# A change to a kernel

A Trainium2 kernel in raw Bass. Each change is traced through the code before it is run; then its result is given, and at the end why.

## The inputs

The reference program's inputs, by name, type and shape:

~~~text
L0_attn_a_x: float32 [2, 1024, 512]
L0_attn_a_w_qkv: float32 [1536, 512]
L0_attn_a_w_out: float32 [512, 512]
L0_attn_b_in_proj_w: float32 [2320, 512]
L0_attn_b_conv_w: float32 [1280, 1, 4]
L0_attn_b_conv_b: float32 [1280]
L0_attn_b_A_log: float32 [16]
L0_attn_b_D: float32 [16]
L0_attn_b_dt_bias: float32 [16]
L0_attn_b_norm_w: float32 [1024]
L0_attn_b_out_proj_w: float32 [512, 1024]
L0_ffn_gate_w: float32 [8, 512]
L0_ffn_w1: float32 [8, 704, 512]
L0_ffn_w2: float32 [8, 512, 352]
~~~

## The kernel

This version passes the check below. Parts that the changes do not touch are left out, as marked.

~~~python
from contextlib import ExitStack, contextmanager
import concourse.bass as bass
from concourse import mybir
F32 = mybir.dt.float32
BF16 = mybir.dt.bfloat16
F32R = mybir.dt.float32r
I32 = mybir.dt.int32
U32 = mybir.dt.uint32
ALU = mybir.AluOpType
ACT = mybir.ActivationFunctionType
AX = mybir.AxisListType
P = 128
BATCH, SEQ, D = 2, 1024, 512
ROWS = BATCH * SEQ
# ... lines 15 to 17 left out
KD = D // P
EPS = 1e-5
NEG = -1e30
HEADS, HD = 16, 32
HG = P // HD
WIN = P
EXPERTS, TOPK, INTER = 8, 2, 352
KI = -(-INTER // P)
LAST_I = INTER - (KI - 1) * P
SLOTS = -(-(TOPK * ROWS + EXPERTS * (P - 1)) // (2 * P)) * 2
SPARE = P
W1E = KD * 2 * INTER
W2E = KI * D
INNER, STATE, MHEADS, MHD, TAPS = 1024, 128, 16, 64, 4
BLK = 64
# ... lines 33 to 35 left out
WIN_COLS = 2 * INNER + 2 * STATE + MHEADS
class Chain:
    def __init__(self, eng, sem, turn=0, per_turn=0):
        self.eng, self.sem, self.turn, self.per_turn, self.n = eng, sem, turn, per_turn, 0
# ... lines 40 to 48 left out
def cut(arena, at, *shape):
    n = 1
    for s in shape:
        n *= s
    v = arena[:, at:at + n]
    if len(shape) == 2:
        v = v.rearrange("p (a b) -> p a b", b=shape[1])
    if len(shape) == 3:
        v = v.rearrange("p (a b c) -> p a b c", b=shape[1], c=shape[2])
    return v, at + n
def spread(ap, axis, n):
    v = ap.unsqueeze(axis)
    shape = list(v.shape)
    shape[axis] = n
    return v.broadcast_to(shape)
@contextmanager
def stage_semaphores(nc, tag):
    taken = []
    def sem(name):
        taken.append(nc.alloc_semaphore(name=f"{tag}_{name}"))
        return taken[-1]
# ... lines 70 to 72 left out
class Core:
    def __init__(self, nc, ctx):
        self.nc, self.ctx = nc, ctx
        self.bank = [ctx.enter_context(nc.psum_tensor(f"bank{i}", [P, 512], F32)) for i in range(8)]
        def sb(name, shape, dt=F32):
            return ctx.enter_context(nc.sbuf_tensor(name, shape, dt))
        self.pool_dma = {tag: [ctx.enter_context(nc.semaphore(f"{tag}_{name}"))
                               for name in ("gathered0", "gathered1", "added")] for tag in ("moe_a", "moe_b")}
# ... lines 81 to 83 left out
        self.zero = sb("zero", [P, 8])
# ... lines 85 to 92 left out
        self.before = sb("before", [P, P], BF16)
# ... lines 94 to 99 left out
        self.gate = sb("gate", [P, KD, EXPERTS])
        self.logits = sb("logits", [P, TILES, EXPERTS])
        self.keep = sb("keep", [P, TURNS_PER_BATCH])
        left = (nc.sbuf_bytes_remaining - 64) // 4 // 8 * 8
        self.arena_offset = -(-nc.sbuf_base // 32) * 32
        self.arena = sb("arena", [P, left])
        self.left = left
        self.w1_at, self.w2_at = 0, EXPERTS * W1E
# ... lines 108 to 114 stand in the diff
        self.w1 = self.arena[:, 0:EXPERTS * W1E]
        self.w2 = self.arena[:, self.w2_at:self.work_at]
class Scoring:
    def __init__(self, core, sem, xn_rows, rows_at, at):
        self.core, self.nc = core, core.nc
        self.xn_out = xn_rows[0:ROWS].rearrange("(t p) d -> t p d", p=P)
        self.xn, rows_at = cut(core.arena, rows_at, D)
        self.xnT, _ = cut(core.arena, rows_at, KD, P)
        self.st, at = cut(core.arena, at, 6)
        self.mv, at = cut(core.arena, at, 2)
        self.var_eps, at = cut(core.arena, at, 1)
        self.rstd, at = cut(core.arena, at, 1)
# ... lines 127 to 139 left out
    def normalise(self, dve, n, x):
# ... lines 141 to 143 left out
        self.nc.vector.tensor_scalar(self.xn, x, self.mv[:, 0:1], self.rstd, ALU.subtract, ALU.mult)\
            .then_inc(self.xn_ready, 1)
    def store(self, sp, n):
        sp.wait_ge(self.xn_ready, n + 1)
        where = slice(n, n + 1) if isinstance(n, int) else bass.ds(n, 1)
        sp.dma_start(self.xn_out[where].rearrange("a p d -> p a d"), self.xn.unsqueeze(1)).then_inc(self.stored, 16)
    def turn(self, pe, n, bank):
        pe.wait_ge(self.xn_ready, n + 1)
        for k in range(KD):
            last = self.nc.tensor.transpose(bank[:, k * P:k * P + P], self.xn[:, k * P:k * P + P], self.core.ident[:])
        last.then_inc(self.turned, 1)
    def turned_out(self, act, n, bank):
        act.wait_ge(self.turned, n + 1)
        after(act, self.made, n)
        self.nc.scalar.activation(self.xnT, bank[:].rearrange("p (a b) -> p a b", b=P), ACT.Copy)\
            .then_inc(self.xnT_ready, 1)
    def product(self, pe, n, bank):
        pe.wait_ge(self.xnT_ready, n + 1)
        for k in range(KD):
            last = self.nc.tensor.matmul(bank[:, 0:EXPERTS], self.xnT[:, k], self.core.gate[:, k],
                                         start=(k == 0), stop=(k == KD - 1))
        last.then_inc(self.made, 1)
    def logits_out(self, dve, n, bank):
        dve.wait_ge(self.made, n + 1)
        self.nc.vector.nop(nofuse=True)
        where = slice(n, n + 1) if isinstance(n, int) else bass.ds(n, 1)
        self.nc.vector.tensor_copy(self.core.logits[:, where].rearrange("p t e -> p (t e)"), bank[:, 0:EXPERTS])\
            .then_inc(self.ready, 1)
def rounded(core, name, at, *shape):
    n = 1
    for s in shape:
        n *= s
    v = core.nc.alloc_sbuf_tensor_at(name, [P, n], F32R, offset=core.arena_offset + 4 * at).ap()
    return cut(v, 0, *shape)[0]
PASSES = ((0, 0), (1, 0), (0, 1))
def make_constants(core, spare_rows, w_qkv):
    nc = core.nc
    with stage_semaphores(nc, "const") as sem, ExitStack() as ctx:
# ... lines 182 to 185 left out
        def _(dve):
            for ap, value in ((core.zero, 0.0), (core.ident, 0.0), (core.identb, 0.0), (core.ones, 1.0),
# ... lines 188 to 192 left out
        def _(pool):
# ... lines 194 to 200 left out
            for b in range(2):
                rows = slice(b * BLK, (b + 1) * BLK)
                m = core.ssd_mask[rows]
                g(nc.gpsimd.affine_select(out=m, in_=m, compare_op=ALU.is_ge, fill=NEG, base=0,
                                          pattern=[[0, MHEADS // 2], [1, BLK]], channel_multiplier=-1))
                g(nc.gpsimd.affine_select(out=core.upto[rows], in_=core.ones[rows, 0:BLK], compare_op=ALU.is_ge,
# ... lines 207 to 230 left out
        def _(sp):
            sp.wait_ge(base_made, 1)
            for rows in spare_rows:
                sp.dma_start(rows, zero_rows).then_inc(zeroed, 16)
            sp.wait_ge(zeroed, 16 * len(spare_rows))
        @block.scalar
        def _(act):
            act.dma_start(core.wqkv, w_qkv).then_inc(core.w_qkv_in, 16)
def attention(core, x_in, x_out, xn_rows, w_out, gate, w1_dram, w2_dram, w2_tail):
    nc, bank = core.nc, core.bank
    arena, at = core.arena, core.att_work_at
    wqkv, wo = core.wqkv, core.wo
# ... lines 243 to 253 stand in the diff
    oT, at = cut(arena, at, KD, P)
    wv_high = rounded(core, "wv_high", at, KD, D)
    wv_parts = (wv_high, rounded(core, "wv_rest", core.att_at, KD, 3 * D)[:, :, 2 * D:3 * D])
    wo_parts = (rounded(core, "wo_high", at + KD * D, KD, D), rounded(core, "wo_rest", core.att_at + 3 * KD * D, KD, D))
    at += 2 * KD * D
# ... lines 259 to 261 left out
    xres, at = cut(arena, at, 2, D)
    st, at = cut(arena, at, 6)
    mv, at = cut(arena, at, 2)
    var_eps, at = cut(arena, at, 1)
    rstd, at = cut(arena, at, 1)
    nmax, at = cut(arena, at, HEADS)
    psum_p, at = cut(arena, at, HEADS)
    rinv, at = cut(arena, at, HEADS)
    scored_at = at
    score_banks = ((bank[2], bank[3]), (bank[4], bank[5]))
    with stage_semaphores(nc, "att") as sem, ExitStack() as ctx:
        x_loaded = [sem("x_loaded0"), sem("x_loaded1")]
        again_loaded = [sem("again_loaded0"), sem("again_loaded1")]
        experts_in, gate_in, w_out_in = sem("experts_in"), sem("gate_in"), sem("w_out_in")
        chains = [sem("chain_first"), sem("chain_loop"), sem("chain_last")]
        cleared = sem("cleared")
# ... lines 278 to 289 stand in the diff
        assert scored.end <= core.left, scored.end - core.left
        block = ctx.enter_context(nc.Block())
        @block.sync
        def _(sp):
            for par in range(2):
                sp.dma_start(x[:, par], x_in[par]).then_inc(x_loaded[par], 16)
            for par in range(2):
# ... lines 297 to 303 stand in the diff
                sp.wait_ge(added, t + 1)
                sp.dma_start(x_out[one(t)].rearrange("a p d -> p a d"), xo.unsqueeze(1)).then_inc(stored, 16)
            def load(t, par):
                sp.wait_ge(xn_ready, t - 1)
                sp.dma_start(x[:, par:par + 1], x_in[one(t)].rearrange("a p d -> p a d")).then_inc(x_loaded[par], 16)
# ... lines 309 to 320 left out
            for t in range(TILES - 4, TILES):
                store(t, t % 2)
                if t < TILES - 2:
                    load_again(t + 2, t % 2)
# ... lines 325 to 336 stand in the diff
                nc.gpsimd.tensor_tensor(rstd, var_eps, core.mhalf[:], ALU.pow).then_inc(rstd_ready, 1)
            def split(whole, parts, done, count):
                nc.gpsimd.tensor_copy(parts[0], whole).then_inc(done, 1)
                pool.wait_ge(done, count + 1)
                nc.gpsimd.tensor_tensor(parts[1], whole, parts[0], ALU.subtract).then_inc(done, 1)
# ... lines 342 to 370 left out
        def _(dve):
# ... lines 372 to 379 left out
            def normalise(n, par):
                dve.wait_ge(rstd_ready, n + 1)
                after(dve, x_turned, n)
                nc.vector.tensor_scalar(xn, x[:, par], mv[:, 0:1], rstd, ALU.subtract, ALU.mult).then_inc(xn_ready, 1)
# ... lines 384 to 390 stand in the diff
                    after(dve, probs_ready, 4 * t)
                for pair in range(2):
                    last = nc.vector.tensor_reduce(
                        nmax[:, HG * g + 2 * pair:HG * g + 2 * pair + 2],
# ... lines 395 to 403 left out
            def weights_out(t, g):
                heads = slice(HG * g, HG * g + HG)
# ... lines 406 to 408 left out
                nc.vector.tensor_tensor(probs[:, g % 2], probs[:, g % 2], spread(rinv[:, heads], 2, 2 * P), ALU.mult)\
# ... lines 410 to 415 left out
            def step(link, t, par, turn, first=False, front=True, load=True):
# ... lines 417 to 421 left out
                    add_input(t - 1, 1 - par, turn if par else turn - 1)
                if not first:
                    dve.wait_ge(added, t)
                    scored.statistics(dve, link, xo)
# ... lines 426 to 431 stand in the diff
                    statistics(link, t + 2, par, turn + 1)
                if front:
                    keys_out(t + 1, 1 - par)
                if not first:
# ... lines 436 to 438 left out
                if front:
                    row_max(t + 1, 0)
                probs_out(t, 3)
                if front:
# ... lines 443 to 456 stand in the diff
            row_max(0, 1)
            step(link, 0, 0, 0, first=True)
            link = Chain(dve, chains[1], 0, 4)
            step(link, 1, 1, 0)
# ... lines 461 to 470 left out
            step(link, TILES - 1, 1, TURNS - 1, front=False, load=False)
# ... lines 472 to 477 left out
        def _(act):
            def by_chunk(v):
                return v.rearrange("p (a b) -> p a b", b=P)
            def rows_out(n):
                act.wait_ge(x_turned, n + 1)
                after(act, k_made, n)
                after(act, x_split, 2 * n)
                nc.scalar.activation(xnT, by_chunk(bank[0][:]), ACT.Copy).then_inc(xnT_ready, 1)
            def queries_out(n, par):
                act.wait_ge(q_made, n + 1)
# ... lines 488 to 496 stand in the diff
                nc.scalar.activation(v[:, par], bank[0][:], ACT.Copy).then_inc(v_ready, 1)
            def exponentials(t, g):
                act.wait_ge(max_ready, 4 * t + g + 1)
                after(act, sums_read, 4 * (t - 1) + g + 1)
                after(act, probs_turned, 8 * t + 2 * (g - 1))
                for r in range(HG):
                    h = HG * g + r
# ... lines 504 to 507 left out
            def o_out(t):
# ... lines 509 to 512 left out
                nc.scalar.activation(oT, by_chunk(bank[7][:]), ACT.Copy).then_inc(oT_ready, 1)
            def step(t, par, first=False, front=True):
# ... lines 515 to 519 left out
                if front:
                    rows_out(t + 1)
                exponentials(t, 2)
                if front:
                    queries_out(t + 1, 1 - par)
# ... lines 525 to 534 stand in the diff
            with act.Fori(1, TURNS - 1) as i:
                for par in range(2):
                    step(2 * i + par, par)
            step(TILES - 2, 0)
            step(TILES - 1, 1, front=False)
# ... lines 540 to 542 left out
        def _(pe):
            def turn_rows(n):
                pe.wait_ge(xn_ready, n + 1)
                after(pe, v_ready, n)
                for k in range(KD):
                    last = nc.tensor.transpose(bank[0][:, k * P:k * P + P], xn[:, k * P:k * P + P], core.ident[:])
                last.then_inc(x_turned, 1)
            def channels(n, first, free, done):
                pe.wait_ge(free, n + 1)
                for c in range(KD):
                    for k in range(KD):
                        last = nc.tensor.matmul(bank[0][:, c * P:c * P + P],
                                                wqkv[:, k, first + c * P:first + c * P + P], xnT[:, k],
                                                start=(k == 0), stop=(k == KD - 1))
# ... lines 557 to 559 left out
            def keys(n):
                channels(n, D, q_ready, k_made)
            def new_values(n):
                pe.wait_ge(k_ready, n + 1)
                pe.wait_ge(x_split, 2 * n + 2)
                for a, b in PASSES:
                    for k in range(KD):
                        last = nc.tensor.matmul(bank[0][:], x_parts[a][:, k], wv_parts[b][:, k],
                                                start=((a, b, k) == (0, 0, 0)), stop=((a, b) == PASSES[-1] and k == KD - 1))
                last.then_inc(v_made, 1)
            def scores(t, par, turn, g):
                if g == 0:
                    pe.wait_ge(q_ready, t + 1)
                    pe.wait_ge(k_ready, t + 1)
                after(pe, probs_ready, 4 * t + g - 1)
                for r in range(HG):
                    out = score_banks[g % 2][r // 2][:, (r % 2) * 2 * P:(r % 2 + 1) * 2 * P]
                    if par == 0:
                        which = 1 - (TURNS_PER_BATCH - turn % TURNS_PER_BATCH) // TURNS_PER_BATCH
                        mask = core.att_mask[:, bass.ds(which, 1)].rearrange("p a j -> p (a j)")
# ... lines 580 to 587 stand in the diff
                for half, b in ((0, 6), (1, 1)):
                    if g == 1 and half == 1:
                        after(pe, added, t)
                    if g == 2:
# ... lines 592 to 597 left out
            def values(t, g):
# ... lines 599 to 602 left out
                for s in range(2):
                    for r in range(HG):
                        h = HG * g + r
                        last = nc.tensor.matmul(bank[7][HD * r:HD * r + HD, g * P:g * P + P],
                                                v[:, s, h * HD:h * HD + HD], probsT[:, r // 2, 2 * (r % 2) + s],
                                                start=(s == 0), stop=(s == 1))
                last.then_inc(pv_made, 1)
            def output(t):
                pe.wait_ge(o_split, 2 * t + 2)
                for a, b in PASSES:
                    for k in range(KD):
                        last = nc.tensor.matmul(bank[1][:], o_parts[a][:, k], wo_parts[b][:, k],
                                                start=((a, b, k) == (0, 0, 0)), stop=((a, b) == PASSES[-1] and k == KD - 1))
                last.then_inc(out_made, 1)
            def step(t, par, turn, first=False, front=True):
                turn_probs(t, 0)
                scores(t, par, turn, 2)
                if front:
# ... lines 621 to 624 left out
                if front:
# ... lines 626 to 631 left out
                if front:
# ... lines 633 to 637 left out
                if front:
# ... lines 639 to 641 left out
                if front:
                    scores(t + 1, 1 - par, turn_next, 1)
                values(t, 3)
                if front:
# ... lines 646 to 662 left out
            step(TILES - 1, 1, TURNS - 1, front=False)
# ... lines 664 to 667 left out
def load_w1(core, eng, w1_dram, w1_of, done):
    for e in w1_of:
        eng.dma_start(core.w1[:, e * W1E:(e + 1) * W1E], w1_dram[:, e]).then_inc(done, 16)
def load_w2(core, eng, w2_dram, w2_tail, done):
    w2 = core.w2.rearrange("p (e k d) -> p e k d", e=EXPERTS, k=KI)
    eng.dma_start(w2[:, :, 0:KI - 1], w2_dram).then_inc(done, 16)
    eng.dma_start(w2[0:LAST_I, :, KI - 1], w2_tail).then_inc(done, 16)
def experts(core, tag, x_rows, xn_rows, w1_dram, w2_dram, w2_tail, w1_of, in_w):
    arena, at = core.arena, core.work_at
    index, at = cut(arena, at, SLOTS)
    weight, at = cut(arena, at, SLOTS)
    owner, at = cut(arena, at, SLOTS)
    index, owner = index.bitcast(U32), owner.bitcast(I32)
    with stage_semaphores(core.nc, tag) as sem:
        weights_in = sem("weights_in")
        sort_rows(core, sem, index, weight, owner, at, w1_dram, w2_dram, w2_tail, w1_of, weights_in)
        run_slots(core, tag, sem, x_rows, xn_rows, index, weight, owner, weights_in, 16 * (len(w1_of) + 2), in_w, at)
def sort_rows(core, sem, index, weight, owner, at, w1_dram, w2_dram, w2_tail, w1_of, weights_in):
    nc, bank, arena = core.nc, core.bank, core.arena
    E, T, K = EXPERTS, TILES, TOPK
    logits = core.logits
    best, at = cut(arena, at, T, 8)
    which, at = cut(arena, at, T, 8)
    which_f, at = cut(arena, at, T, K)
    chosen, at = cut(arena, at, K, T * E)
    both, at = cut(arena, at, (T + 1) * E)
    both = both.bitcast(BF16)[:, 0:(T + 1) * E].rearrange("p (t e) -> p t e", e=E)
    gap, at = cut(arena, at, T)
    gap_exp, at = cut(arena, at, T)
    den, at = cut(arena, at, T)
    w, at = cut(arena, at, K, T)
    need, at = cut(arena, at, E)
    need_i, at = cut(arena, at, E)
    slots_i, at = cut(arena, at, E)
    slots, at = cut(arena, at, E)
    end, at = cut(arena, at, E)
    start, at = cut(arena, at, E)
    place, at = cut(arena, at, T * E)
    picked, at = cut(arena, at, K, T * E)
    entry, at = cut(arena, at, K * T)
    entry_i, at = cut(arena, at, K * T)
    slot_i, at = cut(arena, at, K * T)
    spot_i, at = cut(arena, at, K * T)
    slot, at = cut(arena, at, K * T)
    spot, at = cut(arena, at, K * T)
    at_spot, at = cut(arena, at, K * T, P)
    by_slot, at = cut(arena, at, 3, K * T, SLOTS)
    empty, at = cut(arena, at, SLOTS)
    index_f, at = cut(arena, at, SLOTS)
    past, at = cut(arena, at, SLOTS, E)
    owner_f, at = cut(arena, at, SLOTS)
# ... lines 719 to 722 left out
    with nc.Block() as block:
        @block.sync
        def _(sp):
            load_w1(core, sp, w1_dram, w1_of, weights_in)
            load_w2(core, sp, w2_dram, w2_tail, weights_in)
        @block.vector
        def _(dve):
# ... lines 730 to 736 left out
            nc.vector.tensor_tensor(gap, best[:, :, 1], best[:, :, 0], ALU.subtract).then_inc(gap_ready, 1)
            link(nc.vector.tensor_copy(which_f, which.bitcast(U32)[:, :, 0:K]))
            for k in range(K):
                last = nc.vector.tensor_tensor(chosen[:, k].rearrange("p (t e) -> p t e", e=E),
                                               spread(core.count[:, 0:E], 1, T), spread(which_f[:, :, k], 2, E),
# ... lines 742 to 749 left out
            link(nc.vector.tensor_tensor(w[:, 1], gap_exp, w[:, 0], ALU.mult))
            dve.wait_ge(ranks_made, 1)
            link(nc.vector.tensor_scalar(need, bank[0][:, T * E:(T + 1) * E], float(P - 1), None, ALU.add))
# ... lines 753 to 755 left out
            link(nc.vector.tensor_tensor_scan(end, slots, core.zero[:, 0:E], 0.0, ALU.add, ALU.add))
            link(nc.vector.tensor_tensor(start, end, slots, ALU.subtract))
            link(nc.vector.tensor_scalar(start, start, float(P), None, ALU.mult))
            link(nc.vector.tensor_tensor(place.rearrange("p (t e) -> p t e", e=E),
                                         bank[0][:, 0:T * E].rearrange("p (t e) -> p t e", e=E),
                                         spread(start, 1, T), ALU.add))
            link(nc.vector.tensor_tensor(picked, chosen, spread(place, 1, K), ALU.mult))
# ... lines 763 to 768 left out
            for k in range(K):
                part = slice(k * T, (k + 1) * T)
                link(nc.vector.tensor_tensor(at_spot[:, part], spread(core.count[:], 1, T),
                                             spread(spot[:, part], 2, P), ALU.is_equal))
                link(nc.vector.tensor_tensor(by_slot[:, 2, part], spread(core.count[:, 0:SLOTS], 1, T),
                                             spread(slot[:, part], 2, SLOTS), ALU.is_equal))
                nc.vector.tensor_tensor(by_slot[:, 0, part], by_slot[:, 2, part], spread(core.rowid[:], 2, SLOTS),
                                        ALU.mult)
                nc.vector.tensor_tensor(by_slot[:, 1, part], by_slot[:, 2, part], spread(w[:, k], 2, SLOTS),
                                        ALU.mult).then_inc(tables_ready, 1)
            link(nc.vector.tensor_tensor(past, spread(core.count[:, 0:SLOTS], 2, E), spread(end, 1, SLOTS), ALU.is_ge))
            link(nc.vector.tensor_reduce(owner_f, past, AX.X, ALU.add))
            link(nc.vector.tensor_scalar(owner_f, owner_f, float(E - 1), None, ALU.min))
            link(nc.vector.tensor_copy(owner, owner_f))
            dve.wait_ge(lists_made, 1)
            link(nc.vector.tensor_scalar(empty, bank[1][:, 2 * SLOTS:3 * SLOTS], -1.0, 1.0, ALU.mult, ALU.add))
            link(nc.vector.scalar_tensor_tensor(out=index_f, in0=empty, scalar=core.spareid[:], in1=bank[1][:, 0:SLOTS],
                                                op0=ALU.mult, op1=ALU.add))
# ... lines 787 to 789 left out
        def _(act):
# ... lines 791 to 793 left out
        def _(pe):
# ... lines 795 to 797 left out
            for t in range(T):
                last = nc.tensor.matmul(bank[0][:, (t + 1) * E:(T + 1) * E].rearrange("p (t e) -> p t e", e=E),
                                        core.onesb[:], spread(both[:, t], 1, T - t), start=False, stop=(t == T - 1))
# ... lines 801 to 807 left out
def run_slots(core, tag, sem, x_rows, xn_rows, index, weight, owner, weights_in, weights_count, in_w, at):
    nc, bank, arena = core.nc, core.bank, core.arena
    rows, at = cut(arena, at, 2, D)
    rowsT, at = cut(arena, at, 2, KD * P)
    silu, at = cut(arena, at, 2, INTER)
    actT, at = cut(arena, at, 2, KI, P)
    y, at = cut(arena, at, 2, D)
    from_rows, at = cut(arena, at, 2)
    to_rows, at = cut(arena, at, 2)
    from_rows, to_rows = from_rows.bitcast(U32), to_rows.bitcast(U32)
    assert at <= core.w_in_at
    w1 = core.w1.rearrange("p (e n) -> p e n", e=EXPERTS)
    w2 = core.w2.rearrange("p (e n) -> p e n", e=EXPERTS)
# ... lines 821 to 827 left out
    with nc.Block() as block:
        @block.sync
        def _(sp):
            if in_w is not None:
                sp.wait_ge(rows_turned, 2)
                sp.dma_start(core.arena[:, core.w_in_at:core.left], in_w.rearrange("p k n -> p (k n)"))\
# ... lines 834 to 836 left out
        def _(pool):
            def gather(s, par):
# ... lines 839 to 843 left out
                nc.gpsimd.indirect_dma_start(
                    out=rows[:, par], out_offset=None, in_=xn_rows,
# ... lines 846 to 869 left out
        def _(act):
            def turned(s, par):
                act.wait_ge(rows_turned, s + 1)
                after(act, up_made, s - 1)
                nc.scalar.activation(rowsT[:, par], bank[0][:], ACT.Copy).then_inc(rowsT_ready, 1)
# ... lines 875 to 878 left out
            def result(s, par):
                act.wait_ge(y_made, s + 1)
                after(act, added, 16 * (s - 1))
                nc.scalar.activation(y[:, par], bank[6 + par][:], ACT.Copy).then_inc(y_ready, 1)
# ... lines 883 to 898 left out
        def _(dve):
            def product(s, par):
# ... lines 901 to 903 left out
                nc.vector.scalar_tensor_tensor(out=silu[:, par], in0=silu[:, par], scalar=weight[:, bass.ds(s, 1)],
                                               in1=bank[2 + 2 * par][:, 0:INTER], op0=ALU.mult, op1=ALU.mult)\
# ... lines 906 to 925 left out
        def _(pe):
            def turn(s, par, turn):
                pe.wait_ge(gathered[par], 16 * turn + 16)
                after(pe, rowsT_ready, s)
                for k in range(KD):
                    last = nc.tensor.transpose(bank[0][:, k * P:k * P + P], rows[:, par, k * P:k * P + P],
                                               core.ident[:])
                last.then_inc(rows_turned, 1)
            def up(s, par, part, e):
# ... lines 935 to 937 left out
                for k in range(KD):
                    at = (2 * k + part) * INTER
                    last = nc.tensor.matmul(bank[1 + 2 * par + part][:, 0:INTER], rowsT[:, par, k * P:k * P + P],
                                            w1[:, bass.ds(e, 1), at:at + INTER].rearrange("p a n -> p (a n)"),
                                            start=(k == 0), stop=(k == KD - 1))
# ... lines 943 to 951 left out
            def expert_of(s):
                return pe.value_load(owner[0:1, bass.ds(s, 1)], min_val=0, max_val=EXPERTS - 1)
# ... lines 954 to 987 left out
def mamba(core, x_in, x_out, xn_rows, out_w, conv_w, conv_b, a_log, d_skip, dt_bias, norm_w):
    nc, bank, arena = core.nc, core.bank, core.arena
    H = MHEADS
    halo = TAPS - 1
    at = core.mamba_at
    w_in, _ = cut(arena, core.w_in_at, KD, WIN_COLS)
    w_out, at = cut(arena, at, KY, D)
    taps, at = cut(arena, at, CB, TAPS)
    tap_bias, at = cut(arena, at, CB)
    norm, at = cut(arena, at, KY)
    a_row, at = cut(arena, at, H)
    d_row, at = cut(arena, at, H)
    dtb_row, at = cut(arena, at, H)
    x, at = cut(arena, at, 2, D)
    xres, at = cut(arena, at, 2, D)
    xn, at = cut(arena, at, D)
    xnT, at = cut(arena, at, KD, P)
    cin = []
    for par in range(2):
        c, at = cut(arena, at, CB, halo + P)
        cin.append(c)
    conv, at = cut(arena, at, CB, P)
    xc, at = cut(arena, at, 2, CB, P)
    zs, at = cut(arena, at, 2, INNER)
    decays, at = cut(arena, at, 2, H // 2, BLK)
    mixed, at = cut(arena, at, H, P)
    steps = core.halves
    xs_at = at
    xs, at = cut(arena, at, INNER)
    xskip, at = cut(arena, at, INNER)
    xdt, at = cut(arena, at, INNER)
    xlast, at = cut(arena, at, INNER)
    state, at = cut(arena, at, INNER)
    ysum, at = cut(arena, at, INNER)
    y, at = cut(arena, at, INNER)
    state_mid = y
    yT, at = cut(arena, at, KY, P)
    xo, at = cut(arena, at, D)
    b_rows, at = cut(arena, at, 2, STATE)
    st, at = cut(arena, at, 6)
    mv, at = cut(arena, at, 2)
    var_eps, at = cut(arena, at, 1)
    rstd, at = cut(arena, at, 1)
    u, at = cut(arena, at, H)
    mag, at = cut(arena, at, H)
    e_mag, at = cut(arena, at, H)
    ratio, at = cut(arena, at, H)
    ratio2, at = cut(arena, at, H)
    series, at = cut(arena, at, H)
    dt, at = cut(arena, at, 2, H)
    da, at = cut(arena, at, 2, H)
    da_parts, at = cut(arena, at, 2, H)
    sums, at = cut(arena, at, 4 * H)
    ncs, at = cut(arena, at, H)
    gap, at = cut(arena, at, H)
    to_end, at = cut(arena, at, H)
    exps, at = cut(arena, at, 3 * H)
    carried, at = cut(arena, at, H)
    squares, at = cut(arena, at, 1)
    mean_eps, at = cut(arena, at, 1)
    rinv, at = cut(arena, at, 1)
# ... lines 1049 to 1055 left out
    with stage_semaphores(nc, "mam") as sem, ExitStack() as ctx:
# ... lines 1057 to 1060 left out
        cleared, a_exp, a_ready = sem("cleared"), sem("a_exp"), sem("a_ready")
# ... lines 1062 to 1077 left out
        scored = Scoring(core, sem, xn_rows, xs_at, scored_at)
# ... lines 1079 to 1082 left out
        def by_chunk(v):
            return v.rearrange("p (a b) -> p a b", b=P)
        @block.sync
        def _(sp):
# ... lines 1087 to 1123 left out
        def _(pool):
            for zeros in (b_rows, mixed):
                nc.gpsimd.memset(zeros, 0.0).then_inc(cleared, 1)
# ... lines 1127 to 1162 left out
            pool.wait_ge(cleared, 5)
# ... lines 1164 to 1177 left out
        def _(dve):
            def layer_norm(link, n, par, turn):
# ... lines 1180 to 1186 left out
                nc.vector.tensor_scalar(xn, x[:, par], mv[:, 0:1], rstd, ALU.subtract, ALU.mult).then_inc(xn_ready, 1)
            def time_steps(link, n, par):
# ... lines 1189 to 1201 left out
                link(nc.vector.scalar_tensor_tensor(out=series, in0=series, scalar=1.0, in1=ratio,
                                                    op0=ALU.add, op1=ALU.mult))
                link(nc.vector.tensor_scalar(u, u, 0.0, None, ALU.max))
                link(nc.vector.scalar_tensor_tensor(out=dt[:, par], in0=series, scalar=2.0, in1=u,
                                                    op0=ALU.mult, op1=ALU.add))
                nc.vector.tensor_tensor(da[:, par], dt[:, par], a_row, ALU.mult).then_inc(da_ready, 1)
# ... lines 1208 to 1211 left out
                nc.vector.tensor_tensor(da_parts[:, 1], da[:, par], da_parts[:, 0], ALU.subtract)\
                    .then_inc(parts_ready, 1)
            def halo_in(link, n, par, keep):
                after(dve, cin_ready, 3 * n)
                link(nc.vector.tensor_scalar(cin[par][:, :, 0:halo], cin[1 - par][:, :, P:P + halo], keep, None,
                                             ALU.mult))
            def convolve(link, n, par, part):
                dve.wait_ge(cin_ready, 3 * n + part + 1)
                dve.wait_ge(tap_ready, 3 * n + part + 1)
                for k in range(halo):
                    for c in range(parts[part].start, parts[part].stop):
                        last = nc.vector.scalar_tensor_tensor(out=conv[:, c], in0=cin[par][:, c, k:k + P],
                                                              scalar=taps[:, c, k:k + 1], in1=conv[:, c],
                                                              op0=ALU.mult, op1=ALU.add)
# ... lines 1226 to 1230 left out
            def turned_out(t):
                dve.wait_ge(y_turned, t + 1)
                after(dve, out_made, t)
                for half in range(2):
                    part = slice(4 * half, 4 * half + 4)
                    last = nc.vector.tensor_tensor(yT[:, part], by_chunk(bank[5 + half][:]),
                                                   spread(norm[:, part], 2, P), ALU.mult)
                last.then_inc(yT_ready, 1)
                dve.wait_ge(squares_ready, t + 1)
                nc.vector.tensor_scalar(mean_eps, squares, 1.0 / INNER, EPS, ALU.mult, ALU.add).then_inc(mean_ready, 1)
            def put_out(t, par, turn):
# ... lines 1242 to 1245 left out
                nc.vector.scalar_tensor_tensor(out=xo, in0=bank[7][:], scalar=rinv, in1=xres[:, par],
                                               op0=ALU.mult, op1=ALU.add).then_inc(added, 1)
            def step(link, t, turn, par, before, front):
# ... lines 1249 to 1251 left out
                link(nc.vector.tensor_scalar(ncs, sums[:, CS:CS + H], -1.0, None, ALU.mult))
# ... lines 1253 to 1259 left out
                nc.vector.tensor_tensor(by_head(xdt), by_head(xs), spread(dt[:, par], 2, MHD), ALU.mult)\
# ... lines 1261 to 1263 left out
                nc.vector.tensor_scalar(carried, exps[:, H:2 * H], keep, None, ALU.mult).then_inc(carried_ready, 1)
                if front:
# ... lines 1266 to 1273 left out
                for g in range(2):
                    dve.wait_ge(decays_ready, 2 * t + g + 1)
                    heads = slice(g * H // 2, (g + 1) * H // 2)
                    for rows in blocks:
                        nc.vector.tensor_tensor(mixed[rows, heads, rows], decays[rows, g],
                                                spread(small[rows, BC:BC + BLK], 1, H // 2), ALU.mult)\
# ... lines 1280 to 1286 left out
                for half in range(2):
                    part = slice(half * 512, half * 512 + 512)
                    heads = slice(half * H // 2, (half + 1) * H // 2)
# ... lines 1290 to 1294 left out
                    link(nc.vector.tensor_tensor(by_head(state[:, part]), by_head(state_mid[:, part]),
                                                 spread(exps[:, 2 * H:3 * H][:, heads], 2, MHD), ALU.mult))
# ... lines 1297 to 1299 left out
                if front:
                    convolve(link, t + 1, 1 - par, 1)
                    convolve(link, t + 1, 1 - par, 2)
                for half, b in ((0, 3), (1, 4)):
                    part = slice(half * 512, half * 512 + 512)
                    heads = slice(half * H // 2, (half + 1) * H // 2)
                    dve.wait_ge(yo_made, 2 * t + half + 1)
                    nc.vector.tensor_tensor(by_head(ysum[:, part]), by_head(bank[b][:]),
                                            spread(exps[:, heads], 2, MHD), ALU.mult).then_inc(yo_read, 1)
                dve.wait_ge(yd_made, 2 * t + 2)
                dve.wait_ge(yo_read, 2 * t + 2)
                for half in range(2):
                    part = slice(half * 512, half * 512 + 512)
# ... lines 1313 to 1318 left out
                nc.vector.tensor_tensor(y, ysum, zs[:, par], ALU.mult).then_inc(y_ready, 1)
                if before:
                    scored.logits_out(dve, t - 1, small)
            for zeros in (cin[0], cin[1], state):
                nc.vector.memset(zeros, 0.0).then_inc(cleared, 1)
            link = Chain(dve, chains[0])
            layer_norm(link, 0, 0, 0)
            dve.wait_ge(cleared, 5)
            dve.wait_ge(rows_here, 96)
            dve.wait_ge(a_exp, 1)
            nc.vector.tensor_scalar(a_row, a_row, -1.0, None, ALU.mult).then_inc(a_ready, 1)
# ... lines 1330 to 1359 left out
        def _(act):
            def rows_out(n):
                act.wait_ge(x_turned, n + 1)
                after(act, front_made, 5 * n)
                nc.scalar.activation(xnT, by_chunk(bank[0][:]), ACT.Copy).then_inc(xnT_ready, 1)
            def conv_in(n, par, part):
# ... lines 1366 to 1369 left out
                nc.scalar.activation(cin[par][:, c, halo:halo + P],
                                     by_chunk(part_banks[part][:, 0:(c.stop - c.start) * P]), ACT.Copy)\
                    .then_inc(cin_ready, 1)
                act.wait_ge(cin_ready, 3 * n + part + 1)
                for c in range(parts[part].start, parts[part].stop):
                    last = nc.scalar.activation(conv[:, c], cin[par][:, c, halo:halo + P], ACT.Copy,
# ... lines 1376 to 1406 left out
            def step(t, par, before, front):
                if front:
# ... lines 1409 to 1411 left out
                nc.scalar.activation(sums, small[:, CS:CS + 4 * H], ACT.Copy).then_inc(sums_ready, 1)
# ... lines 1413 to 1420 left out
                for half in range(2):
                    nc.scalar.activation(xs[:, half * 512:half * 512 + 512], bank[3 + half][:], ACT.Copy)\
                        .then_inc(xs_ready, 1)
                after(act, st_made, 4 * t)
                for b, rows in enumerate(blocks):
                    nc.scalar.activation(b_rows[rows, b], small[rows, BROWS:BROWS + P], ACT.Copy).then_inc(b_ready, 1)
# ... lines 1427 to 1431 left out
                if front:
# ... lines 1433 to 1436 left out
                if front:
# ... lines 1438 to 1443 left out
                if front:
# ... lines 1445 to 1447 left out
            act.wait_ge(cleared, 5)
# ... lines 1449 to 1467 left out
        def _(pe):
            def turn_rows(n):
                pe.wait_ge(xn_ready, n + 1)
                after(pe, z_ready, 2 * n - 1)
                for k in range(KD):
                    last = nc.tensor.transpose(bank[0][:, k * P:k * P + P], xn[:, k * P:k * P + P], core.ident[:])
                last.then_inc(x_turned, 1)
            def channels(n, part):
# ... lines 1476 to 1481 left out
                for j, c in enumerate(range(parts[part].start, parts[part].stop)):
                    at = INNER + c * P
                    for k in range(KD):
                        last = nc.tensor.matmul(part_banks[part][:, j * P:j * P + P],
                                                w_in[:, k, at:at + P], xnT[:, k], start=(k == 0), stop=(k == KD - 1))
                if part == 0:
                    for k in range(KD):
                        last = nc.tensor.matmul(bank[1][:, DT:DT + H], xnT[:, k], w_in[:, k, INNER + XBC:WIN_COLS],
                                                start=(k == 0), stop=(k == KD - 1))
                last.then_inc(front_made, 1)
            def gate_rows(n, half):
                pe.wait_ge(cin_ready, 3 * n + 2 + half)
                for k in range(KD):
                    last = nc.tensor.matmul(bank[half][:], xnT[:, k], w_in[:, k, half * 512:half * 512 + 512],
                                            start=(k == 0), stop=(k == KD - 1))
# ... lines 1497 to 1506 left out
            def scan_rows(t, par):
# ... lines 1508 to 1516 left out
                for rows in blocks:
                    last = nc.tensor.matmul(small[rows, BC:BC + BLK], B[:, rows], C[:, rows], start=True, stop=True)
# ... lines 1519 to 1561 left out
            def from_states(t, par):
                C = xc[:, par, KY + 1]
                for half, b in ((0, 3), (1, 4)):
                    pe.wait_ge(state_ready, 2 * t + half + 1)
                    for rows, held in zip(blocks, (state_mid, state)):
                        last = nc.tensor.matmul(bank[b][rows, :], C[:, rows], held[:, half * 512:half * 512 + 512],
                                                start=True, stop=True)
                    last.then_inc(yo_made, 1)
            def step(t, par, before, front):
                if front:
# ... lines 1572 to 1575 left out
                if front:
# ... lines 1577 to 1583 left out
                if front:
                    channels(t + 1, 1)
                block_states(t)
                if front:
# ... lines 1588 to 1593 left out
                if front:
# ... lines 1595 to 1597 left out
                if front:
# ... lines 1599 to 1604 left out
            pe.wait_ge(cleared, 5)
# ... lines 1606 to 1618 left out
def hybrid_block(nc, x, w_qkv, w_out, in_w, conv_w, conv_b, a_log, d_skip, dt_bias, norm_w, out_w, gate, w1, w2, w2_tail, out):
    def tiles(rows):
        return rows[0:ROWS].rearrange("(t p) d -> t p d", p=P)
    with ExitStack() as ctx:
        core = Core(nc, ctx)
        mid = nc.dram_tensor("mid_rows", (ROWS + SPARE, D), F32).ap()
        xn_rows = nc.dram_tensor("normalised_rows", (ROWS + SPARE, D), F32).ap()
# ... lines 1626 to 1632 stand in the diff
    import numpy as _np
    return _np.ascontiguousarray(w.T.reshape(-1, 128, w.shape[0]).transpose(1, 0, 2))
def kernel(**inputs):
    import numpy as _np
# ... lines 1637 to 1641 left out
    n_e, two_i, d = w1.shape
    inner = w2.shape[2]
    whole = inner // 128 * 128
    w1 = w1.transpose(2, 0, 1).reshape(d // 128, 128, n_e, two_i).transpose(1, 2, 0, 3).reshape(128, n_e, -1)
    w2 = w2.transpose(2, 0, 1)
    taps = a["L0_attn_b_conv_w"].shape[2]
    laid = {
# ... lines 1649 to 1651 left out
        "in_w": _by_partition(a["L0_attn_b_in_proj_w"]),
# ... lines 1653 to 1661 left out
        "w2": w2[:whole].reshape(whole // 128, 128, n_e, d).transpose(1, 2, 0, 3),
        "w2_tail": w2[whole:],
# ... lines 1664 to 1666 left out
    for name, v in laid.items():
        v = _np.ascontiguousarray(v)
        arrays[f"in_{name}_dram"] = v
        args.append(nc.dram_tensor(f"in_{name}_dram", v.shape, _mybir.dt.from_np(v.dtype), kind="ExternalInput").ap())
    rows = laid["x"].shape[0]
    args.append(nc.dram_tensor("out_dram", (rows + 128, d), _mybir.dt.float32, kind="ExternalOutput").ap())
    hybrid_block(nc, *args)
    r = _run(nc, [arrays], core_ids=[0])
    return r.results[0]["out_dram"][:rows].reshape(a["L0_attn_a_x"].shape)
~~~

## The check

Each version is built for the chip and then run in the instruction-level simulator with its race detector on. The run must end, and the outputs must be finite and agree with the reference within bounds. A version can fail by a data race, a semaphore race, a deadlock, NaN or inf, wrong values, a read of memory that it has not written, or a refusal by the build. The simulator fills memory that was never written with NaN and refuses most reads of bytes that still belong to an earlier tile.

## Change 1, to the kernel above

~~~diff
--- before.py
+++ after.py
@@ -108,7 +108,8 @@
         self.work_at = self.w2_at + EXPERTS * W2E
         self.mamba_experts = 4
         self.mamba_at = self.mamba_experts * W1E
-        self.att_at = self.w2_at
+        self.att_experts = 6
+        self.att_at = self.att_experts * W1E
         self.w_in_at = left - KD * WIN_COLS
         self.wqkv, self.att_work_at = cut(self.arena, self.att_at, KD, 3 * D)
         self.wo, self.att_work_at = cut(self.arena, self.att_work_at, KD, D)
@@ -243,11 +244,11 @@
     x, at = cut(arena, at, 2, D)
     xn, at = cut(arena, at, D)
     xnT, at = cut(arena, at, KD, P)
-    qz = []
-    for par in range(2):
-        q, at = cut(arena, at, HG, KD, P)
-        qz.append(q)
-    kT, at = cut(arena, at, KD, 2, P)
+    q_parts = [[rounded(core, f"q{par}_{part}", at + (2 * par + part) * HG * KD * P, HG, KD, P) for part in range(2)]
+               for par in range(2)]
+    at += 4 * HG * KD * P
+    k_parts = [rounded(core, f"k_{part}", at + part * KD * 2 * P, KD, 2 * P) for part in range(2)]
+    at += 2 * KD * 2 * P
     v, at = cut(arena, at, 2, D)
     probs, at = cut(arena, at, 2, HG, 2 * P)
     probsT, at = cut(arena, at, 2, 4, P)
@@ -278,12 +279,17 @@
         var_ready, rstd_ready, xn_ready = sem("var_ready"), sem("rstd_ready"), sem("xn_ready")
         x_turned, xnT_ready = sem("x_turned"), sem("xnT_ready")
         q_made, k_made, v_made = sem("q_made"), sem("k_made"), sem("v_made")
+        q_high_ready, k_high_ready = sem("q_high_ready"), sem("k_high_ready")
         q_ready, k_ready, v_ready = sem("q_ready"), sem("k_ready"), sem("v_ready")
         scores_made, max_ready, probs_ready = sem("scores_made"), sem("max_ready"), sem("probs_ready")
         probs_turned, probsT_ready, pv_made = sem("probs_turned"), sem("probsT_ready"), sem("pv_made")
         oT_ready = sem("oT_ready")
         sums_read, weights_ready = sem("sums_read"), sem("weights_ready")
         wv_split, wo_split = sem("wv_split"), sem("wo_split")
+        zeros = spread(core.zero[:], 1, HG * KD * P // 8)
+        def flat(v):
+            return v.rearrange("p a b c -> p (a b c)" if len(v.shape) == 4 else "p a b -> p (a b)")\
+                .rearrange("p (a b) -> p a b", b=8)
         x_split, o_split = sem("x_split"), sem("o_split")
         out_made, added, stored = sem("out_made"), sem("added"), sem("stored")
         scored = Scoring(core, sem, xn_rows, scored_at, scored_at + 2 * D)
@@ -297,7 +303,7 @@
                 sp.dma_start(xres[:, par], x_in[par]).then_inc(again_loaded[par], 16)
             sp.dma_start(core.gate[:], gate).then_inc(gate_in, 16)
             sp.dma_start(wo, w_out).then_inc(w_out_in, 16)
-            load_w1(core, sp, w1_dram, range(EXPERTS), experts_in)
+            load_w1(core, sp, w1_dram, range(core.att_experts), experts_in)
             def one(t):
                 return slice(t, t + 1) if isinstance(t, int) else bass.ds(t, 1)
             def store(t, par):
@@ -325,12 +331,9 @@
                 scored.store(sp, t)
             sp.wait_ge(stored, 16 * TILES)
             sp.wait_ge(scored.stored, 16 * TILES)
-            sp.wait_ge(experts_in, 16 * EXPERTS)
+            sp.wait_ge(experts_in, 16 * core.att_experts)
         @block.gpsimd
         def _(pool):
-            nc.gpsimd.memset(qz[0], 0.0).then_inc(cleared, 1)
-            nc.gpsimd.memset(qz[1], 0.0).then_inc(cleared, 1)
-            nc.gpsimd.memset(kT, 0.0).then_inc(cleared, 1)
             nc.gpsimd.memset(v, 0.0).then_inc(cleared, 1)
             def norm_power(n):
                 pool.wait_ge(var_ready, n + 1)
@@ -384,7 +387,19 @@
             def keys_out(n, par):
                 dve.wait_ge(k_made, n + 1)
                 after(dve, scores_made, 4 * n)
-                nc.vector.tensor_copy(kT[:, :, par], bank[0][:].rearrange("p (a b) -> p a b", b=P)).then_inc(k_ready, 1)
+                whole = bank[0][:].rearrange("p (a b) -> p a b", b=P)
+                high, rest = (part[:, :, par * P:par * P + P] for part in k_parts)
+                nc.vector.tensor_copy(high, whole).then_inc(k_high_ready, 1)
+                dve.wait_ge(k_high_ready, n + 1)
+                nc.vector.tensor_tensor(rest, whole, high, ALU.subtract).then_inc(k_ready, 1)
+            def queries_rest(n, par):
+                dve.wait_ge(q_high_ready, n + 1)
+                for r in range(HG):
+                    rows = slice(HD * r, HD * r + HD)
+                    last = nc.vector.scalar_tensor_tensor(
+                        out=q_parts[par][1][rows, r], in0=bank[0][rows, :].rearrange("p (a b) -> p a b", b=P),
+                        scalar=float(HD) ** -0.5, in1=q_parts[par][0][rows, r], op0=ALU.mult, op1=ALU.subtract)
+                last.then_inc(q_ready, 1)
             def row_max(t, g):
                 dve.wait_ge(scores_made, 4 * t + g + 1)
                 if g == 0:
@@ -426,6 +441,8 @@
                 probs_out(t, 1)
                 if not first:
                     scored.normalise(dve, t - 1, xo)
+                if front:
+                    queries_rest(t + 1, 1 - par)
                 row_max(t, 3)
                 weights_out(t, 2)
                 if load:
@@ -443,14 +460,18 @@
                     row_max(t + 1, 1)
                 if load:
                     normalise(t + 2, par)
-            dve.wait_ge(cleared, 4)
             link = Chain(dve, chains[0])
             statistics(link, 0, 0, 0)
             normalise(0, 0)
+            for part in range(2):
+                nc.vector.tensor_copy(flat(q_parts[0][part]), zeros).then_inc(cleared, 1)
+                nc.vector.tensor_copy(flat(k_parts[part]), zeros[:, 0:KD * 2 * P // 8]).then_inc(cleared, 1)
             statistics(link, 1, 1, 0)
             dve.wait_ge(wv_split, 1)
             nc.vector.tensor_tensor(wv_parts[1], wqkv[:, :, 2 * D:3 * D], wv_parts[0], ALU.subtract)\
                 .then_inc(wv_split, 1)
+            dve.wait_ge(cleared, 7)
+            queries_rest(0, 0)
             keys_out(0, 0)
             normalise(1, 1)
             row_max(0, 0)
@@ -488,9 +509,9 @@
                 after(act, scores_made, 4 * (n - 1))
                 for r in range(HG):
                     rows = slice(HD * r, HD * r + HD)
-                    last = nc.scalar.activation(qz[par][rows, r], by_chunk(bank[0][rows, :]), ACT.Copy,
+                    last = nc.scalar.activation(q_parts[par][0][rows, r], by_chunk(bank[0][rows, :]), ACT.Copy,
                                                 scale=float(HD) ** -0.5)
-                last.then_inc(q_ready, 1)
+                last.then_inc(q_high_ready, 1)
             def new_values_out(n, par):
                 act.wait_ge(v_made, n + 1)
                 after(act, pv_made, 4 * n)
@@ -525,10 +546,12 @@
                 exponentials(t, 3)
                 if not first:
                     scored.turned_out(act, t - 1, bank[6])
-            act.wait_ge(cleared, 4)
+            for part in range(2):
+                nc.scalar.activation(flat(q_parts[1][part]), zeros, ACT.Copy).then_inc(cleared, 1)
             rows_out(0)
             act.wait_ge(core.w_qkv_in, 16)
             nc.scalar.activation(wv_parts[0], wqkv[:, :, 2 * D:3 * D], ACT.Copy).then_inc(wv_split, 1)
+            act.wait_ge(cleared, 7)
             queries_out(0, 0)
             for par in range(2):
                 step(par, par, first=(par == 0))
@@ -580,8 +603,9 @@
                     else:
                         mask = core.att_mask[:, 2]
                     nc.tensor.matmul(out, core.identb[:], mask, start=True, stop=False)
-                    last = nc.tensor.matmul(out, qz[par][:, r, g], kT[:, g].rearrange("p a j -> p (a j)"),
-                                            start=False, stop=True)
+                    for a, b in PASSES:
+                        last = nc.tensor.matmul(out, q_parts[par][a][:, r, g], k_parts[b][:, g],
+                                                start=False, stop=((a, b) == PASSES[-1]))
                 last.then_inc(scores_made, 1)
             def turn_probs(t, g):
                 pe.wait_ge(weights_ready, 4 * t + g + 1)
@@ -1626,7 +1650,7 @@
         weights = (w1, w2, w2_tail)
         make_constants(core, [rows[ROWS:ROWS + SPARE] for rows in (mid, xn_rows, out)], w_qkv)
         attention(core, tiles(x), tiles(mid), xn_rows, w_out, gate, *weights)
-        experts(core, "moe_a", mid, xn_rows, *weights, range(0), in_w)
+        experts(core, "moe_a", mid, xn_rows, *weights, range(core.att_experts, EXPERTS), in_w)
         mamba(core, tiles(mid), tiles(out), xn_rows, out_w, conv_w, conv_b, a_log, d_skip, dt_bias, norm_w)
         experts(core, "moe_b", out, xn_rows, *weights, range(core.mamba_experts, EXPERTS), None)
 def _by_partition(w):
~~~

### Trace

1. The hunks, in order.
- H1: `att_experts = 6`; `att_at` moves from `w2_at` = 8·2816 = 22528 to 6·2816 = 16896 words. `wqkv`, `wo` and the attention work area move with it.
- H2: `qz` (2×2048 words) and `kT` (1024) become F32R `q_parts` (4×2048) and `k_parts` (2×1024), made by `rounded`.
- H3: semaphores `q_high_ready`, `k_high_ready`; `zeros`, a broadcast of `core.zero`; `flat`.
- H4, H5: SP loads experts 0..5 and waits `experts_in` 96.
- H5 too: three Pool memsets go; Pool keeps one `cleared` increment.
- H6: `keys_out` writes high and rest; new `queries_rest` on DVE reads `bank[0]` and increments `q_ready`.
- H7: `queries_rest(t + 1, 1 - par)` enters the DVE step.
- H8: DVE clears `q_parts[0]` and `k_parts` (4 increments); its wait becomes `cleared` 7, placed later.
- H9: ACT `queries_out` writes the high part and increments `q_high_ready`.
- H10: ACT clears `q_parts[1]` (2 increments) and waits `cleared` 7.
- H11: score matmuls run three `PASSES`.
- H12: `moe_a` loads experts 6 and 7.

2. Space and overlap. The old layout used 4096 + 1024 = 5120 words; the new one uses 8192 + 2048 = 10240, a growth of 5120. `att_at` falls by 5632, so `scored.end` falls by 512 words and the assertion holds. Inside H2, four q parts start at 0, 2048, 4096, 6144 and `at += 8192`; k parts start at 0 and 1024 and `at += 2048`. Experts 0..5 fill words 0..16895, ending just below `wqkv` at 16896. No ranges collide.

3. Expert weights. Can `wqkv` overwrite an expert that is later used? Experts 6, 7 lie at 16896..22527, under the attention area. `sort_rows` reloads them via `load_w1(..., w1_of, ...)`, and `weights_count` = 16·(2+2) = 64 matches two w1 and two w2 DMAs. These loads sit in the following block, where `load_w2` already overwrote attention buffers. `moe_b` reloads 4..7, which includes both. SP's last wait, 96, equals six DMAs of 16.

4. `cleared`. Pool gives 1, DVE 2×2 = 4, ACT 2: total 7. Both waits are for 7, the full total, so no subset of increments meets them. Can the waits cycle? DVE's clears follow `normalise(0, 0)`, which needs only `rstd_ready` and `x_loaded`. ACT's clears come first in its stream. ACT's `rows_out(0)` needs `x_turned` 1, from `xn_ready` 1, already given. ACT then increments `wv_split`, DVE passes `wv_split` 1 and waits 7, and all seven arrive. The removed early waits covered `qz`, `kT` and `v`; the first writers `queries_out(0, 0)`, `queries_rest`, `keys_out` and `new_values_out` all stand behind the new waits. The `after(act, x_split, 0)` in `rows_out(0)` asks nothing.

5. `zeros`. `core.zero` is written by the DVE memset list in `make_constants`. Its shape after `spread` is [128, 256, 8]; `flat(q_parts)` is 2048/8 = [128, 256, 8]; `flat(k_parts)` is [128, 128, 8] against `zeros[:, 0:128]`. The clears are written under the same names (`q0_0`, `k_1`, …) that PE later reads. The off-band rows of each q part and the unused key half hold zeros before the first score.

6. `bank[0]` hand-over for tile n. PE makes Q (`q_made` n+1). ACT reads four quadrants and increments `q_high_ready` on the last activation. DVE waits `q_high_ready` n+1 and only then reads the bank, so the two readers do not overlap; the Trainium skill, page "PSUM — Partial Sum Buffer", counts read against read on one bank and quadrant as a collision. PE `keys(n)` waits `q_ready` n+1, which now comes after DVE's last read. `new_values` waits `k_ready` n+1, given by the subtraction, the last reader of K. For n = 0, 1, 15 the counts are 1, 2, 16; `front=False` at t = 15 skips both producers alike.

7. Same-engine read after write in `keys_out`: `rest` reads `high`, which the previous DVE instruction wrote. `dve.wait_ge(k_high_ready, n + 1)` stands between them. The overwrite of key half `par` is guarded by `after(dve, scores_made, 4 * n)`, which precedes both writes.

8. Overwrite of `q_parts[par][1]` for tile n. Its earlier readers are the scores of tile n−2. ACT waits `scores_made` 4(n−1) before the high write, and DVE waits on ACT's increment, so the order carries through. For n = 2 this is 4, all groups of tile 0; for n = 15 it is 56, all of tile 13. PE's read of both parts follows `q_ready` t+1, and thereby `q_high_ready`.

9. Deadlock from the new DVE position. `queries_rest(t+1)` follows `probs_out(t, 1)` and `scored.normalise(t-1)`, and precedes `row_max(t, 3)` and `weights_out(t, 2)`. ACT's order is `rows_out(t+1)`, `exponentials(t, 2)`, `queries_out(t+1)`. `exponentials(t, 2)` needs `max_ready` 4t+3, `sums_read` 4t−1 and `probs_turned` 8t+2. If `row_max(t, 2)` came after the new call, the wait would be circular; of tile t, the printed part after it shows only `row_max(t, 3)`, so group 2 likely lies in the omitted lines above. `queries_out` needs `q_made` t+2. PE must therefore reach the queries of t+1 without `weights_ready` for group 2, and `keys(t+1)` now blocks PE until DVE arrives. Everything DVE needs earlier (`probs_turned` for group 1, `out_made` t) must precede `keys(t+1)` on PE, and the queries must precede `turn_probs(t, 2)`. The PE order at lines 621 to 641 is left out. On the printed lines no cycle forms.

10. Operand legality. `scalar_tensor_tensor` has one PSUM input and one SBUF input, both starting at partition 32r, within the limit of one PSUM tensor input. `tensor_tensor(rest, whole, high)` likewise has one PSUM input. F32R outputs from ACT and DVE are 4-byte SBUF writes at word offsets. The score matmul has 128 stationary columns, output from partition 0, and 256 moving columns, matching `out`'s 256. On mixing a bf16 mask matmul with F32R matmuls in one group, the Trainium skill does not say; accumulation is fp32 in PSUM.

11. Values. Each `out` group runs the mask with `start=True`, then three accumulations, before the next `start` in that bank clears bits; matmuls complete in program order on TensorE. The sum is qh·kh + qr·kh + qh·kr, missing only qr·kr, a product of two rounding residues. `rest` = scale·Q − high uses the same 32^−0.5 as ACT.

12. Weighing. Space shrinks, counts agree, and every new access has a wait before it. The riskiest new access is DVE's read of `bank[0]` in `queries_rest`, closed before by `dve.wait_ge(q_high_ready, n + 1)` and after by `last.then_inc(q_ready, 1)`. The remaining doubt is a cycle through the unprinted PE order. The forecast is a pass.

Verdict before the run: it passes the check (chance of passing: 77 in 100).

### Result

The version passed the check.

## Why change 1 passed

A near version read memory that it had not written, or went out of bounds:

~~~text
RuntimeError: Attempt to read data for sbuf tensor q0_0_174 (id: 28) accessed memory that's potentially conflicting with
  - arena (line 78, 
~~~

From that version to this one:

~~~diff
--- before.py
+++ after.py
@@ -247,10 +247,7 @@
     q_parts = [[rounded(core, f"q{par}_{part}", at + (2 * par + part) * HG * KD * P, HG, KD, P) for part in range(2)]
                for par in range(2)]
-    q_at = [at + 2 * par * HG * KD * P for par in range(2)]
     at += 4 * HG * KD * P
     k_parts = [rounded(core, f"k_{part}", at + part * KD * 2 * P, KD, 2 * P) for part in range(2)]
-    k_at, at = at, at + 2 * KD * 2 * P
-    q_zeros = [arena[:, q_at[par]:q_at[par] + 2 * HG * KD * P] for par in range(2)]
-    k_zeros = arena[:, k_at:at]
+    at += 2 * KD * 2 * P
     v, at = cut(arena, at, 2, D)
     probs, at = cut(arena, at, 2, HG, 2 * P)
@@ -290,4 +287,8 @@
         sums_read, weights_ready = sem("sums_read"), sem("weights_ready")
         wv_split, wo_split = sem("wv_split"), sem("wo_split")
+        zeros = spread(core.zero[:], 1, HG * KD * P // 8)
+        def flat(v):
+            return v.rearrange("p a b c -> p (a b c)" if len(v.shape) == 4 else "p a b -> p (a b)")\
+                .rearrange("p (a b) -> p a b", b=8)
         x_split, o_split = sem("x_split"), sem("o_split")
         out_made, added, stored = sem("out_made"), sem("added"), sem("stored")
@@ -334,6 +335,5 @@
         @block.gpsimd
         def _(pool):
-            for zeros in (q_zeros[1], v):
-                nc.gpsimd.memset(zeros, 0.0).then_inc(cleared, 1)
+            nc.gpsimd.memset(v, 0.0).then_inc(cleared, 1)
             def norm_power(n):
                 pool.wait_ge(var_ready, n + 1)
@@ -464,11 +464,12 @@
             statistics(link, 0, 0, 0)
             normalise(0, 0)
-            for zeros in (q_zeros[0], k_zeros):
-                nc.vector.memset(zeros, 0.0).then_inc(cleared, 1)
+            for part in range(2):
+                nc.vector.tensor_copy(flat(q_parts[0][part]), zeros).then_inc(cleared, 1)
+                nc.vector.tensor_copy(flat(k_parts[part]), zeros[:, 0:KD * 2 * P // 8]).then_inc(cleared, 1)
             statistics(link, 1, 1, 0)
             dve.wait_ge(wv_split, 1)
             nc.vector.tensor_tensor(wv_parts[1], wqkv[:, :, 2 * D:3 * D], wv_parts[0], ALU.subtract)\
                 .then_inc(wv_split, 1)
-            dve.wait_ge(cleared, 4)
+            dve.wait_ge(cleared, 7)
             queries_rest(0, 0)
             keys_out(0, 0)
@@ -546,8 +547,10 @@
                 if not first:
                     scored.turned_out(act, t - 1, bank[6])
+            for part in range(2):
+                nc.scalar.activation(flat(q_parts[1][part]), zeros, ACT.Copy).then_inc(cleared, 1)
             rows_out(0)
             act.wait_ge(core.w_qkv_in, 16)
             nc.scalar.activation(wv_parts[0], wqkv[:, :, 2 * D:3 * D], ACT.Copy).then_inc(wv_split, 1)
-            act.wait_ge(cleared, 4)
+            act.wait_ge(cleared, 7)
             queries_out(0, 0)
             for par in range(2):
~~~

The weakest place was the zero fill of the new F32R tensors. `rounded` allocates `q0_0`, `q0_1`, `q1_0`, `q1_1`, `k_0` and `k_1` as tensors of their own over `arena` bytes. `queries_out` and `queries_rest` write only `[rows, r]`, 32 partitions per `r`. The score matmul reads `q_parts[par][a][:, r, g]` on all 128, so 96 partitions must come from the clear.

The near version cleared through the other name: `q_zeros = [arena[:, ...]]`, `k_zeros = arena[:, k_at:at]`. Its message says a read of `q0_0_174` met memory "potentially conflicting with" `arena`. The reader is not named; it is likely the first score matmul on tile 0.

The rule comes from the simulator's check and this message: for most reads, bytes read under one tensor name must have been last written under that name. The effect on a chip is not run.

This version writes under the right names: `tensor_copy(flat(q_parts[0][part]), zeros)`, `flat(k_parts[part])` and ACT's `flat(q_parts[1][part])`. `cleared` totals 1 + 4 + 2 = 7, and both `wait_ge(cleared, 7)` lines put the fills before the first writers. The original kernel was safe because `qz` and `kT` were `cut` from `arena` and cleared under that name.

The second risk, DVE reading `bank[0]`, is closed by `dve.wait_ge(q_high_ready, n + 1)` and by moving `q_ready` to DVE.

The trace in hindsight. The forecast was right. Step 5 decided it: the clears are written under the names that PE reads. Step 12 ranked the `bank[0]` read as riskiest, but the near version failed at the fill. Its "every new access has a wait before it" is false: ACT's two fills of `q_parts[1]` stand before every wait in ACT's stream of this block, and rely on `make_constants`, called earlier, for `core.zero`.

Step 4 is loose in "`normalise(0, 0)`, which needs only `rstd_ready` and `x_loaded`": its printed waits are `rstd_ready` n+1 and `after(dve, x_turned, n)`, with n = 0, and the trace reads such a count of 0 as asking nothing. `x_loaded` is not among them and can come only through the `statistics` call before it, whose lines are left out. The conclusion stands.

Step 9 rested on left-out lines for `row_max(t, 2)` and the PE order; the run ended, so the simulator found no cycle. Step 4 placed `new_values_out` and step 5 the value of `core.zero` on partly omitted lines. Step 10's doubt on a bf16 mask with F32R passes is settled for the build and simulator only.

To carry over. When a change places a newly named tensor over arena bytes and later writes only part of it, check that the zero fill is written through the new name and that the `cleared` waits count every fill they must cover and every increment that is ordered neither after the wait nor after the increments it counts.
